# Deeper expert ring (8 to 12 slots): split down-projection buffer, relocated sums buffer, slot-row loads issued from the scalar queue

A Trainium2 kernel in raw Bass, reviewed for correctness before it was run.

## The reference

~~~python
import numpy as np
import jax
import jax.numpy as jnp
def _softmax(x, axis=-1):
    return jax.nn.softmax(x, axis=axis)
def _gelu(x):
    return jax.nn.gelu(x, approximate=True)
def _silu(x):
    return jax.nn.silu(x)
def _sigmoid(x):
    return jax.nn.sigmoid(x)
def _layernorm(x, axis=-1, eps=1e-05):
    m = jnp.mean(x, axis=axis, keepdims=True)
    v = jnp.var(x, axis=axis, keepdims=True)
    return (x - m) / jnp.sqrt(v + eps)
def _scatter_add(tgt, idx, src, axis=0):
    return tgt.at[idx].add(src)
def _segment_sum(src, seg, n):
    return jax.ops.segment_sum(src, seg, n)
kernel_name = 'mk_adaln_d1_jaxref_r8_17d791'
def setup_inputs(seed: int=0):
    np.random.seed(seed)
    _w = jnp.asarray
    def _L0_attn_setup():
        import jax, jax.numpy as jnp
        import numpy as np
        B, S, H = (2, 256, 256)
        NH, NKV, HD = (16, 8, 128)
        WINDOW = 128
        THETA = 100000.0
        def _rope(x, cos, sin):
            d2 = x.shape[-1] // 2
            x1, x2 = (x[..., :d2], x[..., d2:])
            c = cos[None, :, None, :]
            s = sin[None, :, None, :]
            return jnp.concatenate([x1 * c - x2 * s, x2 * c + x1 * s], axis=-1)
        def _causal_conv2(x, w):
            x_prev = jnp.pad(x, ((0, 0), (1, 0), (0, 0), (0, 0)))[:, :-1]
            return w[None, None, :, 0:1] * x_prev + w[None, None, :, 1:2] * x
        key = jax.random.key(seed)
        ks = jax.random.split(key, 5)
        hidden = jax.random.normal(ks[0], (B, S, H), jnp.float32)
        W_pack = jax.random.normal(ks[1], (H, NH * HD + 2 * NKV * HD), jnp.float32) * H ** (-0.5)
        W_o = jax.random.normal(ks[2], (NH * HD, H), jnp.float32) * (NH * HD) ** (-0.5)
        conv_k = jax.nn.softmax(jax.random.normal(ks[3], (NKV, 2), jnp.float32), axis=-1)
        conv_v = jax.nn.softmax(jax.random.normal(ks[4], (NKV, 2), jnp.float32), axis=-1)
        return {'hidden': hidden, 'W_pack': W_pack, 'W_o': W_o, 'conv_k': conv_k, 'conv_v': conv_v}
    _L0_attn_in = _L0_attn_setup()
    def _L0_ffn_setup():
        import jax, jax.numpy as jnp
        import numpy as np
        B, S, H = (2, 256, 256)
        E, K, F = (32, 4, 176)
        FS = 704
        EPS = 1e-06
        CAP = 128
        key = jax.random.key(seed)
        ks = jax.random.split(key, 10)
        s = 0.02
        return {'hidden_states': jax.random.normal(ks[0], (B, S, H), jnp.float32), 'w_norm': 1.0 + 0.02 * jax.random.normal(ks[1], (H,), jnp.float32), 'w_router': s * jax.random.normal(ks[2], (H, E), jnp.float32), 'w_gate': s * jax.random.normal(ks[3], (E, H, F), jnp.float32), 'w_up': s * jax.random.normal(ks[4], (E, H, F), jnp.float32), 'w_down': s * jax.random.normal(ks[5], (E, F, H), jnp.float32), 'sw_gate': s * jax.random.normal(ks[6], (H, FS), jnp.float32), 'sw_up': s * jax.random.normal(ks[7], (H, FS), jnp.float32), 'sw_down': s * jax.random.normal(ks[8], (FS, H), jnp.float32), 'w_shared_gate': s * jax.random.normal(ks[9], (H, 1), jnp.float32)}
    _L0_ffn_in = _L0_ffn_setup()
    _L0_c = _w((lambda *s: np.random.randn(*s).astype(np.float32) * 0.05)(8, 256))
    _L0_wmod = _w((lambda *s: np.random.randn(*s).astype(np.float32) * 0.05)(256, 6 * 256) * 256 ** (-0.5))
    _d = {'L0_attn_hidden': _L0_attn_in['hidden'], 'L0_attn_W_pack': _L0_attn_in['W_pack'], 'L0_attn_W_o': _L0_attn_in['W_o'], 'L0_attn_conv_k': _L0_attn_in['conv_k'], 'L0_attn_conv_v': _L0_attn_in['conv_v'], 'L0_ffn_w_norm': _L0_ffn_in['w_norm'], 'L0_ffn_w_router': _L0_ffn_in['w_router'], 'L0_ffn_w_gate': _L0_ffn_in['w_gate'], 'L0_ffn_w_up': _L0_ffn_in['w_up'], 'L0_ffn_w_down': _L0_ffn_in['w_down'], 'L0_ffn_sw_gate': _L0_ffn_in['sw_gate'], 'L0_ffn_sw_up': _L0_ffn_in['sw_up'], 'L0_ffn_sw_down': _L0_ffn_in['sw_down'], 'L0_ffn_w_shared_gate': _L0_ffn_in['w_shared_gate'], 'L0_c': _L0_c, 'L0_wmod': _L0_wmod}
    _x0 = _d['L0_attn_hidden']
    _d['L0_attn_hidden'] = jax.random.normal(jax.random.fold_in(jax.random.key(seed), 1), (8, 256, 256), dtype=_x0.dtype)
    del _x0
    return _d
def reference(L0_attn_hidden, L0_attn_W_pack, L0_attn_W_o, L0_attn_conv_k, L0_attn_conv_v, L0_ffn_w_norm, L0_ffn_w_router, L0_ffn_w_gate, L0_ffn_w_up, L0_ffn_w_down, L0_ffn_sw_gate, L0_ffn_sw_up, L0_ffn_sw_down, L0_ffn_w_shared_gate, L0_c, L0_wmod):
    def _L0_attn_ref(hidden, W_pack, W_o, conv_k, conv_v):
        import jax, jax.numpy as jnp
        import numpy as np
        B, S, H = (2, 256, 256)
        NH, NKV, HD = (16, 8, 128)
        WINDOW = 128
        THETA = 100000.0
        def _rope(x, cos, sin):
            d2 = x.shape[-1] // 2
            x1, x2 = (x[..., :d2], x[..., d2:])
            c = cos[None, :, None, :]
            s = sin[None, :, None, :]
            return jnp.concatenate([x1 * c - x2 * s, x2 * c + x1 * s], axis=-1)
        def _causal_conv2(x, w):
            x_prev = jnp.pad(x, ((0, 0), (1, 0), (0, 0), (0, 0)))[:, :-1]
            return w[None, None, :, 0:1] * x_prev + w[None, None, :, 1:2] * x
        b, s, _ = hidden.shape
        qkv = hidden @ W_pack
        q = qkv[..., :NH * HD].reshape(b, s, NH, HD)
        k = qkv[..., NH * HD:NH * HD + NKV * HD].reshape(b, s, NKV, HD)
        v = qkv[..., NH * HD + NKV * HD:].reshape(b, s, NKV, HD)
        inv_freq = 1.0 / THETA ** (jnp.arange(0, HD, 2, dtype=jnp.float32) / HD)
        freqs = jnp.outer(jnp.arange(s, dtype=jnp.float32), inv_freq)
        cos, sin = (jnp.cos(freqs), jnp.sin(freqs))
        q = _rope(q, cos, sin)
        k = _rope(k, cos, sin)
        k = _causal_conv2(k, conv_k)
        v = _causal_conv2(v, conv_v)
        group = NH // NKV
        k = jnp.repeat(k, group, axis=2)
        v = jnp.repeat(v, group, axis=2)
        scores = jnp.einsum('bqhd,bkhd->bhqk', q, k) / jnp.sqrt(jnp.float32(HD))
        i = jnp.arange(s)[:, None]
        j = jnp.arange(s)[None, :]
        mask = (j <= i) & (i - j < WINDOW)
        scores = jnp.where(mask[None, None], scores, jnp.finfo(scores.dtype).min)
        probs = jax.nn.softmax(scores, axis=-1)
        out = jnp.einsum('bhqk,bkhd->bqhd', probs, v).reshape(b, s, NH * HD)
        return out @ W_o
    def _L0_ffn_ref(hidden_states, w_norm, w_router, w_gate, w_up, w_down, sw_gate, sw_up, sw_down, w_shared_gate):
        import jax, jax.numpy as jnp
        import numpy as np
        B, S, H = (2, 256, 256)
        E, K, F = (32, 4, 176)
        FS = 704
        EPS = 1e-06
        CAP = 128
        inp = hidden_states
        xf = inp.astype(jnp.float32)
        var = jnp.mean(xf * xf, axis=-1, keepdims=True)
        x = (w_norm * (xf * jax.lax.rsqrt(var + EPS))).astype(inp.dtype)
        Bq, Sq, Hq = x.shape
        x = x.reshape(-1, Hq)
        T = Bq * Sq
        logits = x @ w_router
        probs = jax.nn.softmax(logits.astype(jnp.float32), axis=-1)
        w_topk, sel = jax.lax.top_k(probs, K)
        w_topk = w_topk.astype(x.dtype)
        flat_e = sel.reshape(-1)
        order = jnp.argsort(flat_e)
        sorted_e = flat_e[order]
        counts = jnp.zeros((E,), jnp.int32).at[flat_e].add(1)
        starts = jnp.cumsum(counts) - counts
        pos = jnp.arange(T * K) - starts[sorted_e]
        tok = order // K
        valid = pos < CAP
        dest = jnp.where(valid, pos, CAP)
        buf = jnp.zeros((E, CAP + 1, Hq), x.dtype).at[sorted_e, dest].set(x[tok])
        buf = buf[:, :CAP]
        g = jnp.einsum('ech,ehf->ecf', buf, w_gate)
        u = jnp.einsum('ech,ehf->ecf', buf, w_up)
        y = jnp.einsum('ecf,efh->ech', jax.nn.silu(g) * u, w_down)
        wv = w_topk.reshape(-1)[order] * valid.astype(x.dtype)
        gath = y[sorted_e, jnp.minimum(pos, CAP - 1)]
        out = jnp.zeros((T, Hq), x.dtype).at[tok].add(gath * wv[:, None])
        sh = jax.nn.silu(x @ sw_gate) * (x @ sw_up) @ sw_down
        sh = jax.nn.sigmoid(x @ w_shared_gate) * sh
        out = out + sh
        return inp + out.reshape(Bq, Sq, Hq)
    x = L0_attn_hidden
    mod = (_silu(L0_c) @ L0_wmod).reshape(L0_c.shape[0], 6, 1, -1)
    sa, ca, ga, sb, cb, gb = (mod[:, 0], mod[:, 1], mod[:, 2], mod[:, 3], mod[:, 4], mod[:, 5])
    ga = (2 * (ga >= 0) - 1) * jnp.maximum(jnp.abs(ga), 0.25)
    gb = (2 * (gb >= 0) - 1) * jnp.maximum(jnp.abs(gb), 0.25)
    h = _layernorm(x, axis=-1) * (1 + ca) + sa
    x = x + ga * _L0_attn_ref(h, L0_attn_W_pack, L0_attn_W_o, L0_attn_conv_k, L0_attn_conv_v)
    h = _layernorm(x, axis=-1) * (1 + cb) + sb
    x = x + gb * _L0_ffn_ref(h, L0_ffn_w_norm, L0_ffn_w_router, L0_ffn_w_gate, L0_ffn_w_up, L0_ffn_w_down, L0_ffn_sw_gate, L0_ffn_sw_up, L0_ffn_sw_down, L0_ffn_w_shared_gate)
    return x
_drawn_inputs = setup_inputs
def setup_inputs(seed=0):
    import zlib
    import numpy as np
    out = dict(_drawn_inputs(seed))
    spreads = {}
    factors = {'L0_attn_conv_k': 4.403,
     'L0_attn_conv_v': 4.121,
     'L0_ffn_w_norm': 8.0,
     'L0_ffn_w_router': 8.0,
     'L0_ffn_w_gate': 8.0,
     'L0_ffn_w_up': 8.0,
     'L0_ffn_w_down': 8.0,
     'L0_ffn_sw_gate': 8.0,
     'L0_ffn_sw_up': 8.0,
     'L0_ffn_sw_down': 8.0,
     'L0_ffn_w_shared_gate': 8.0}
    for name, (base, spread) in spreads.items():
        noise = np.random.default_rng([zlib.crc32(name.encode()), seed]).standard_normal(out[name].shape)
        drawn = base * np.exp(spread * noise) if base else spread * noise
        out[name] = jnp.asarray(drawn.astype(out[name].dtype))
    for name, factor in factors.items():
        out[name] = (out[name] * factor).astype(out[name].dtype)
    return out
~~~

## The kernel before

This version passed the check below.

Parts that the change does not touch are left out, as marked.

~~~python
from contextlib import ExitStack
import concourse.bass as bass
from concourse import mybir
F32 = mybir.dt.float32
F32R = mybir.dt.float32r
I32 = mybir.dt.int32
ALU = mybir.AluOpType
ACT = mybir.ActivationFunctionType
AXX = mybir.AxisListType.X
PN = 128
B, S, H = 8, 256, 256
HC = H // PN
NH, NKV, HD = 16, 8, 128
E, TOPK, F, CAP = 32, 4, 176, 128
FH = F // 2
FS = 704
FT = -(-FS // PN)
FB = (FT - 1) * PN
FR = FS - FB
NPAIR = B // 2
LAST = NPAIR - 1
TOK = 2 * S
TT = TOK // PN
GROUPS = NKV
UNITS = 4 * GROUPS
NU = UNITS * NPAIR
QKV = (NH + 2 * NKV) * HD
LN_EPS, RMS_EPS = 1e-5, 1e-6
ROPE_OF = {0: 0, 1: 1, 3: 2}
PROB_FLOOR = -87.34
SENTINEL, TAKEN = 1.0, -1000.0
SKIP = 2 * E * CAP
RING = 8
HALF = RING // 2
LCOL = 64
LEAD = 4
W_ORDER = (4, 0, 6, 1, 5, 2, 7, 3)
WC = QKV // 8
W_FREE = NU - UNITS // 2
SW_PARTS = 4
SWC = 2 * FS // SW_PARTS
NSUM = 3
ROW = H + E + 1
TOKEN = H + E
NQSW, NOT = 3, 4
def adaln_block(nc, x, w_pack, w_o, conv_k, conv_v, w_norm, w_router, w_gate, w_up, w_down, sw_gate, sw_up,
                sw_down, w_sgate, c_in, wmod, cos_t, sin_t, mask_t, ident_t, tri_t, ebase_t, out):
    ctx = ExitStack()
    with ctx:
        def sb(name, shape, dt=F32, where=ctx):
            return where.enter_context(nc.sbuf_tensor(name, shape, dt))
        def sem(name):
            return ctx.enter_context(nc.semaphore(name))
        mod_d = nc.dram_tensor("mod_rows", [B, 4 * H], F32, kind="Internal").ap()
        slots_d = nc.dram_tensor("slot_rows", [E * CAP, ROW], F32, kind="Internal").ap()
        acc_d = [nc.dram_tensor(f"expert_sum{i}", [B * S + PN, H], F32, kind="Internal").ap() for i in range(NSUM)]
        base_d = nc.dram_tensor("residual_rows", [B * S, H], F32, kind="Internal").ap()
        xnt_d = nc.dram_tensor("xn_transposed", [NPAIR, PN, 2, HC, TOK], F32, kind="Internal").ap()
        cosT = sb("cosT", [PN, S])
        sinT = sb("sinT", [PN, S])
# ... lines 61 to 79 left out
        carry = sb("carry", [PN, TT + 1, E])
        att = ExitStack()
        hT_hi = sb("hT_hi", [PN, 2, HC, TOK], F32R, att)
        hT_lo = sb("hT_lo", [PN, 2, HC, TOK], F32R, att)
# ... lines 84 to 91 left out
        vN = sb("vN", [PN, 2, TOK], F32, att)
        rows8 = ExitStack()
        c_sb = sb("c_sb", [B, H], F32, rows8)
        sc = sb("sc", [B, H], F32, rows8)
        rows8.close()
        prob = sb("prob", [PN, 2, 3 * PN], F32, att)
        pT = sb("pT", [PN, 2, 3 * PN], F32, att)
# ... lines 99 to 108 left out
        bcm = sb("bcm", [PN, 2, 4 * H], F32, att)
        mods = ExitStack()
        wm = sb("wm", [PN, HC, 6 * H], F32, mods)
        mod = sb("mod", [B, 4 * H], F32, mods)
        gabs = sb("gabs", [B, H], F32, mods)
        gsgn = sb("gsgn", [B, H], F32, mods)
        mods.close()
        xnT_hi = sb("xnT_hi", [PN, HC, TOK], F32R, att)
        xnT_lo = sb("xnT_lo", [PN, HC, TOK], F32R, att)
# ... lines 118 to 125 left out
        top8 = sb("top8", [PN, TT, 8], F32, att)
        key8 = sb("key8", [PN, TT, 8], F32, att)
        red = sb("red", [PN, 4, TT], F32, att)
        ex = sb("ex", [PN, TT, E], F32, att)
        chosen = sb("chosen", [PN, TT, E], F32, att)
        key = sb("key", [PN, TT, E], F32, att)
        late = sb("late", [PN, TT, TOPK], F32, att)
        sidx = sb("sidx", [PN, TT * TOPK], I32, att)
        zz2 = sb("zz2", [PN, TT, E + TOPK], F32, att)
        kept = sb("kept", [PN, TT, E], F32, att)
        proj_w = ExitStack()
        w_hi, w_lo, wraw = {}, {}, {}
        for j in W_ORDER:
            w_hi[j] = sb(f"w_hi{j}", [PN, HC, WC], F32R, proj_w)
            raws = ExitStack()
            wraw[j] = sb(f"wraw{j}", [PN, HC, WC], F32, raws)
            raws.close()
            w_lo[j] = sb(f"w_lo{j}", [PN, HC, WC], F32R, proj_w)
        proj_w.close()
        exps = ExitStack()
        sw_hi = sb("sw_hi", [PN, HC, 2 * FS], F32R, exps)
        sw_stack = ExitStack()
        swraw = sb("swraw", [PN, HC, 2 * FS], F32, sw_stack)
        sw_stack.close()
        sw_lo = sb("sw_lo", [PN, HC, 2 * FS], F32R, exps)
        rings = ExitStack()
        wgu = sb("wgu", [PN, RING, 2, HC, F], F32, rings)
        wd = sb("wd", [FH, RING, 2, H], F32, rings)
        rings.close()
        late_sums = sb("late_sums", [PN, NPAIR - 1, NSUM, TT, H], F32, exps)
        exps.close()
        att.close()
        xs_hi = sb("xs_hi", [PN, 2, HC, TOK], F32R)
        xs_lo = sb("xs_lo", [PN, 2, HC, TOK], F32R)
        hs = sb("hs", [PN, FT, TOK])
        sg2 = sb("sg2", [PN, 2, TOK])
        swd = sb("swd", [PN, FT, H])
        shrow = sb("shrow", [PN, NPAIR * TT, H])
        xe = sb("xe", [PN, RING, ROW])
        xeT = sb("xeT", [PN, 2, H])
        sgl = sb("sgl", [PN, 2, F])
        hh = sb("hh", [PN, 2, F])
        hhT = sb("hhT", [FH, 2, 2 * PN])
        ye = sb("ye", [PN, RING, H])
        slot_w = sb("slot_w", [PN, E])
        slot_token = sb("slot_token", [PN, E], I32)
        gball = sb("gball", [PN, B, H])
        fin = sb("fin", [PN, NPAIR, TT, H])
        first_sums = sb("first_sums", [PN, NSUM, TT, H])
        def sums(q, i):
            return first_sums[:, i, :, :] if q == 0 else late_sums[:, q - 1, i, :, :]
        def bank(name):
            return ctx.enter_context(nc.psum_tensor(name, [PN, 512], F32))
        PJ = [bank("PJ0"), bank("PJ1")]
        U = [bank("U0"), bank("U1"), bank("U2")]
        OUT = [bank("OUT0"), bank("OUT1")]
        XB = bank("XB")
        SC = (U[0], U[1])
        PT = (U[2], OUT[0])
        YE = (OUT[1], XB)
        DN = (OUT[1], U[2])
        def xnt_bank(p, b):
            return OUT[0] if (p, b) == (LAST, 1) else XB
        GU = ((PJ[0], PJ[1]), (U[0], U[1]))
        GU_FLUSH = (U[2], XB)
        def gu_banks(q, f):
            return GU_FLUSH if (q, f) == (0, 1) else GU[f % 2]
        ld_c, ld_ident, ld_wm, ld_xin, ld_xres, ld_bcm = sem("ld_c"), sem("ld_ident"), sem("ld_wm"), sem("ld_xin"), sem("ld_xres"), sem("ld_bcm")
        ld_wmr, ld_const, ld_wr, ld_wo = sem("ld_wmr"), sem("ld_const"), sem("ld_wr"), sem("ld_wo")
        ld_w = [sem(f"ld_w{j}") for j in range(8)]
        st_mod, st_zero, st_base, st_xnt, st_scat = sem("st_mod"), sem("st_zero"), sem("st_base"), sem("st_xnt"), sem("st_scat")
        silu_done, sct_ps, sct_done, mod_ps, rows_done, mod_done, modt_ps, modt_done = (
            sem(n) for n in ("silu_done", "sct_ps", "sct_done", "mod_ps", "rows_done", "mod_done", "modt_ps", "modt_done"))
        w_hi_done, w_lo_done, wr_hi_done, wr_lo_done, fills = (
            sem(n) for n in ("w_hi_done", "w_lo_done", "wr_hi_done", "wr_lo_done", "fills"))
        dve_own, act_own, pool_own = sem("dve_own"), sem("act_own"), sem("pool_own")
# ... lines 202 to 209 left out
        xnt_ps, xnt_hi_done, xnt_lo_done, lg_ps, z_done, ex_done, chosen_done, pos_ps, pos_used, route_done, probs_done, carried = (
            sem(n) for n in ("xnt_ps", "xnt_hi_done", "xnt_lo_done", "lg_ps", "z_done", "ex_done", "chosen_done", "pos_ps", "pos_used", "route_done", "probs_done", "carried"))
        ld_gu = [sem(f"ld_gu{i}") for i in range(HALF)]
        ld_wd = [sem(f"ld_wd{i}") for i in range(HALF)]
        ld_xe = [sem(f"ld_xe{i}") for i in range(HALF)]
        xe_ps, xe_done, told, gu_ps, sgl_done, hh_done, hh_ps, hht_done, ye_ps, ye_done = (
            sem(n) for n in ("xe_ps", "xe_done", "told", "gu_ps", "sgl_done", "hh_done", "hh_ps", "hht_done", "ye_ps", "ye_done"))
        ld_sw, ld_swd, ld_gb = sem("ld_sw"), sem("ld_swd"), sem("ld_gb")
        ld_xs = [sem("ld_xs0"), sem("ld_xs1")]
        ld_bas = [sem(f"ld_bas{q}") for q in range(NPAIR)]
        ld_sums = [sem(f"ld_sums{q}") for q in range(NPAIR)]
        st_acc = [sem(f"st_acc{i}") for i in range(NSUM)]
        st_accz = sem("st_accz")
        gated, based = sem("gated"), sem("based")
        st_out = [sem("st_out0"), sem("st_out1")]
        fin_done = [sem(f"fin_done{q}") for q in range(NPAIR)]
        sw_hi_done, sw_lo_done, sh_ps, sg2_done, hs_done, dn_ps, shrow_done = (
            sem(n) for n in ("sw_hi_done", "sw_lo_done", "sh_ps", "sg2_done", "hs_done", "dn_ps", "shrow_done"))
        class Chain:
            def __init__(self, eng, own):
# ... lines 230 to 234 left out
        W_FIRST = 3
        W_STEPS = (0, 3, 5, 8, 13)
        MOD_STEPS = (14, 17)
        def head_of(l):
            g = l // 4
            return (NH + g, 2 * g, NH + NKV + g, 2 * g + 1)[l % 4]
        def w_chunks(l):
            return W_ORDER.index(head_of(l) * HD // WC) + 1
        def x_pair(p):
            return x[bass.ds(p * TOK, TOK), :].rearrange("(t p) h -> p t h", p=PN)
        def rows(ap, row):
            return ap[bass.ds(row, PN), :]
        def both(ap):
            return ap.unsqueeze(1).broadcast_to([PN, 2, S])
        def pair3(ap):
            return ap.rearrange("p (b s) -> p b s", b=2)
        def rope_number(m):
            return 3 * (m // 4) + ROPE_OF[m % 4]
        def rope_buffer(m):
            g, r = m // 4, m % 4
            return kr[:, :] if r == 0 else qr[:, 0 if r == 1 else 1, g % 2, :]
        def later(n):
            return not isinstance(n, int) or n > 0
        def post_step(n):
            p, l = divmod(n, UNITS)
            return p - 1, l
        def next_step(n):
            p, l = divmod(n, UNITS)
            return p + 1, l
        STEPS = range(-LEAD, NU + 3)
        block = ctx.enter_context(nc.Block())
        @block.sync
        def _(sp):
# ... lines 268 to 288 left out
            sp.wait_ge(fills, 9)
            sp.dma_start(slots_d.rearrange("(s e) h -> s e h", e=E), blank[:, :].unsqueeze(1).broadcast_to([PN, E, ROW])).then_inc(st_zero, 16)
            sp.wait_ge(mod_done, 1)
            sp.dma_start(mod_d, mod[:, :]).then_inc(st_mod, 16)
# ... lines 293 to 309 left out
                sp.dma_start(d.rearrange("(a p) h -> p a h", p=PN),
                             blank[:, 0:H].unsqueeze(1).broadcast_to([PN, B * S // PN + 1, H])).then_inc(st_accz, 16)
            for p in range(NPAIR - 1):
                if p + 2 < NPAIR:
                    next_x(p + 2)
                if p == NPAIR - 2:
                    sp.wait_ge(pj_ps, W_FREE)
                    for at, tail, src in ((0, 2 * FB + FR, sw_gate), (FB, 2 * FB, sw_up)):
                        cols = src.rearrange("(c p) f -> p c f", p=PN)
                        sp.dma_start(swraw[:, :, at:at + FB], cols[:, :, 0:FB]).then_inc(ld_sw, 16)
                        sp.dma_start(swraw[:, :, tail:tail + FR], cols[:, :, FB:FS]).then_inc(ld_sw, 16)
                pair_stores(p)
                pair_loads(p + 1)
            def shared_inputs(q):
                for dst, part in ((xs_hi, 0), (xs_lo, 1)):
                    sp.dma_start(dst[:, q % 2, :, :].bitcast(F32), xnt_d[q, :, part, :, :]).then_inc(ld_xs[q % 2], 16)
            sp.wait_ge(pj_ps, NU)
            sp.wait_ge(st_xnt, 32 * 2)
            shared_inputs(0)
            shared_inputs(1)
            def gate_up_weights(e, i):
                two = slice(2 * i, 2 * i + 2)
                for g, src in enumerate((w_gate, w_up)):
                    sp.dma_start(wgu[:, two, g, :, :].rearrange("p e c f -> p e (c f)"),
                                 src[bass.ds(e, 2), :, :].rearrange("a (p c) f -> p a (c f)", p=PN)).then_inc(ld_gu[i], 16)
            def down_weights(e, i):
                two = slice(2 * i, 2 * i + 2)
                sp.dma_start(wd[:, two, :, :].rearrange("p e c h -> p e (c h)"),
                             w_down[bass.ds(e, 2), :, :].rearrange("a (p c) h -> p a (c h)", p=FH)).then_inc(ld_wd[i], 16)
            sp.wait_ge(y_ps, 2 * NPAIR)
            sp.dma_start(swd[:, 0:FT - 1, :], sw_down[0:(FT - 1) * PN, :].rearrange("(t p) h -> p t h", p=PN)).then_inc(ld_swd, 16)
            sp.dma_start(swd[0:FS - (FT - 1) * PN, FT - 1, :], sw_down[(FT - 1) * PN:FS, :]).then_inc(ld_swd, 16)
            for i in range(HALF):
                sp.wait_ge(sh_ps, i + 2)
                gate_up_weights(2 * i, i)
                down_weights(2 * i, i)
            pair_stores(LAST)
            sp.wait_ge(sh_ps, FT)
            shared_inputs(2)
            def slot_rows(e, i):
                sp.dma_start(xe[:, 2 * i:2 * i + 2, :], slots_d.rearrange("(s e) h -> s e h", e=E)[:, e:e + 2, :]).then_inc(ld_xe[i], 16)
            def residual(q):
                sp.dma_start(fin[:, q, :, :], base_d[q * TOK:(q + 1) * TOK, :].rearrange("(t p) h -> p t h", p=PN)).then_inc(ld_bas[q], 16)
            sp.wait_ge(st_base, 16 * NPAIR)
            sp.wait_ge(st_xnt, 32 * NPAIR)
            sp.wait_ge(lg_ps, NPAIR)
            sp.dma_start(gball[:, :, :], mod_d[:, 3 * H:4 * H].partition_broadcast(PN)).then_inc(ld_gb, 16)
            for q in range(NPAIR):
                residual(q)
            sp.wait_ge(st_scat, 16 * NPAIR * TT * TOPK)
            for i in range(HALF):
                slot_rows(2 * i, i)
            sp.wait_ge(sh_ps, 2 * FT)
            shared_inputs(3)
            for e in range(RING, E, 2):
                i = (e // 2) % HALF
                sp.wait_ge(xe_ps, e + 2 - RING)
                sp.wait_ge(told, (e - RING) // 2 + 1)
                slot_rows(e, i)
                sp.wait_ge(gu_ps, e + 2 - RING)
                gate_up_weights(e, i)
                sp.wait_ge(ye_ps, e + 2 - RING)
                down_weights(e, i)
            for i in range(NSUM):
                sp.wait_ge(st_acc[i], 16 * len(range(i, E, NSUM)))
            for q in (0, LAST, 1, 2):
                for i in range(NSUM):
                    sp.dma_start(sums(q, i), acc_d[i][q * TOK:(q + 1) * TOK, :].rearrange("(t p) h -> p t h", p=PN)).then_inc(ld_sums[q], 16)
            for q in range(LAST):
                sp.wait_ge(fin_done[q], 1)
                sp.dma_start(out[q * TOK:(q + 1) * TOK, :].rearrange("(t p) h -> p t h", p=PN), fin[:, q, :, :]).then_inc(st_out[0], 16)
            sp.wait_ge(st_out[0], 16 * LAST)
            sp.wait_ge(st_out[1], 16 * TT)
        @block.scalar
        def _(act):
            own = Chain(act, act_own)
            act.dma_start(cosT[:, :], cos_t).then_inc(ld_const, 16)
            act.dma_start(sinT[:, :], sin_t).then_inc(ld_const, 16)
            act.wait_ge(ld_c, 16)
            act.activation(sc[:, :], c_sb[:, :], ACT.Silu).then_inc(silu_done, 1)
            act.preload_act_table_set("natural_log_exp_and_others")
            for dst, src in ((mask[:, :], mask_t), (tri[:, :], tri_t),
                             (ebase[:, :], ebase_t), (wnorm[:, :], w_norm.partition_broadcast(PN)),
                             (cwk[:, :], conv_k.rearrange("g t -> (g t)").partition_broadcast(PN)),
                             (cwv[:, :], conv_v.rearrange("g t -> (g t)").partition_broadcast(PN))):
                act.dma_start(dst, src).then_inc(ld_const, 16)
# ... lines 396 to 413 left out
            def project(m):
# ... lines 415 to 417 left out
                if r == 2:
                    if m >= 4:
                        act.wait_ge(pj_dve, m - 3)
                    act.activation(v0[:, :, 1:S + 1], pair3(bank[:, :]), ACT.Copy,
                                   scale=cwv[:, 2 * (G % GROUPS):2 * (G % GROUPS) + 1]).then_inc(pj_act, 1)
                    return
                rope = rope_number(m)
                if rope >= NQSW:
# ... lines 426 to 467 left out
            def post_xnt(p, b):
                act.wait_ge(xnt_ps, 2 * p + (b + 1))
                if b == 0 and p > 0:
                    act.wait_ge(st_xnt, 32 * p)
                    act.wait_ge(lg_ps, p)
# ... lines 473 to 478 left out
            def hooks(n):
                p, l = post_step(n)
                q, _ = next_step(n)
                if n < 0 or n >= NU:
                    return
                if l == 4 and q < NPAIR:
                    prepare_norm(q)
                if l == 5 and p >= 0:
                    post_std(p, 0, 2)
                if q < NPAIR:
# ... lines 489 to 492 left out
                if p >= 0:
# ... lines 494 to 499 left out
                    if l == 22:
                        post_exp(p)
                if p == LAST - 1 and l in (16, 18, 19, 20):
                    shared_high((16, 18, 19, 20).index(l))
            def shared_high(k):
# ... lines 505 to 519 left out
            for n in STEPS:
                if 0 <= n - 1 < NU and n % 4 == 1:
                    v_rows(n // 4)
                if 0 <= n + 3 < NU:
# ... lines 524 to 526 left out
                if 0 <= n - 1 < NU:
                    transposed(n - 1)
                if n % 4 == 2 and n + 2 < NU:
                    k_tap((n + 2) // 4)
                if n in W_STEPS:
# ... lines 532 to 534 left out
                if n == 11:
                    act.wait_ge(ld_wr, 32)
                    act.activation(wr_hi[:, :, :], wr[:, :, :], ACT.Copy).then_inc(wr_hi_done, 1)
                hooks(n)
            def silu_of(q, f):
                act.wait_ge(sh_ps, FT * q + (f + 1))
                if f >= 2 or later(q):
                    act.wait_ge(hs_done, FT * q + (f - 1))
                gate, up = gu_banks(q, f)
                if f < FT - 1:
                    act.activation(sg2[:, f % 2, :], gate[:, :], ACT.Silu).then_inc(sg2_done, 1)
                else:
                    act.activation(sg2[0:FR, f % 2, :], up[FR:2 * FR, :], ACT.Silu).then_inc(sg2_done, 1)
            def shared_rows(q, t):
                act.wait_ge(dn_ps, TT * q + (t + 1))
                act.activation(shrow[:, TT * q + t, :], DN[t % 2][:, 0:H], ACT.Copy, scale=sgate[:, q, t:t + 1]).then_inc(shrow_done, 1)
            def expert_slot(n):
                if 0 <= n - 1 < E:
                    act.wait_ge(gu_ps, n)
                    if n - 1 >= 2:
                        act.wait_ge(hh_done, n - 2)
                    act.activation(sgl[:, (n - 1) % 2, :], SC[(n - 1) % 2][:, 0:F], ACT.Silu).then_inc(sgl_done, 1)
                if 0 <= n - 2 < E:
                    act.wait_ge(hh_ps, n - 1)
                    if n - 2 >= 2:
                        act.wait_ge(ye_ps, n - 3)
                    act.activation(hhT[:, (n - 2) % 2, :], PT[(n - 2) % 2][0:FH, 0:2 * PN], ACT.Copy).then_inc(hht_done, 1)
            silu_of(0, 0)
            silu_of(0, 1)
            silu_of(0, 2)
            act.preload_act_table_set("natural_log_exp_and_others")
            post_std(LAST, 0, 2)
            silu_of(0, 3)
            post_squares(LAST, 0)
            post_squares(LAST, 1)
            act.preload_act_table_set("natural_log_exp_and_others")
            post_rms(LAST)
            silu_of(0, 4)
            silu_of(0, 5)
            post_xnt(LAST, 0)
            post_xnt(LAST, 1)
            shared_rows(0, 0)
            post_exp(LAST)
            for t in range(1, TT):
                shared_rows(0, t)
            for f in range(FT):
                silu_of(1, f)
            for t in range(TT):
                shared_rows(1, t)
            for n in range(E + 3):
                expert_slot(n)
            for q in range(2, NPAIR):
                for f in range(FT):
                    silu_of(q, f)
            for t in range(TT):
# ... lines 590 to 592 left out
        def _(pool):
# ... lines 594 to 605 left out
            def rope(m):
                if m % 4 == 2:
                    return
                n = rope_number(m)
                pool.wait_ge(pj_act, m + 1)
# ... lines 611 to 615 left out
            def scatter(p, c):
                if c == 0:
                    pool.wait_ge(probs_done, p + 1)
                    pool.wait_ge(route_done, p + 1)
                pool.indirect_dma_start(out=slots_d, out_offset=bass.IndirectOffsetOnAxis(ap=sidx[:, c:c + 1], axis=0),
                                        in_=xn[:, p % 2, c // TOPK, :], in_offset=None, bounds_check=E * CAP - 1,
                                        oob_is_err=False).then_inc(st_scat, 16)
# ... lines 623 to 627 left out
            def of_rows(b, part):
                return bcm[:, b, part * H:(part + 1) * H].unsqueeze(1).broadcast_to([PN, 2, H])
            def post_base(p, b):
                h = h2[:, 2 * b:2 * b + 2, :]
# ... lines 632 to 634 left out
            FIRST_SCATTER = 26
            SCATTERS = {}
            at, c = FIRST_SCATTER, 0
            while c < TT * TOPK:
                for _ in range(2 if at % 4 == 3 and at % UNITS not in (3, 15, 19) else 1):
                    if c < TT * TOPK:
                        SCATTERS.setdefault(at, []).append(c)
                        c += 1
                at += 1
            def hooks(n):
                p, l = post_step(n)
                if p >= 0 and n < NU:
                    if l == 3:
                        post_x1(p, 0)
# ... lines 649 to 668 left out
            for i, c in enumerate(rest):
                if i < 2:
                    pool.wait_ge(ot_done, NU - 1 + i)
                else:
                    pool.wait_ge(sh_ps, min(i, FT))
                scatter(LAST - 1, c)
            post_base(LAST, 0)
            post_base(LAST, 1)
            PRODUCT = {4: 1, 6: 2, 7: 3, 9: 4, 10: 5, 12: 6}
            TILE = {2: 0, 13: 1, 15: 2}
            for c in range(TT * TOPK):
                if c in PRODUCT:
                    pool.wait_ge(sh_ps, FT + PRODUCT[c])
                if c in TILE:
                    pool.wait_ge(dn_ps, TT + TILE[c])
                scatter(LAST, c)
            def add_rows(e):
                pool.wait_ge(ye_done, e + 1)
                if e >= NSUM:
                    pool.wait_ge(st_acc[e % NSUM], 16 * (e // NSUM))
                pool.indirect_dma_start(out=acc_d[e % NSUM], out_offset=bass.IndirectOffsetOnAxis(ap=slot_token[:, e:e + 1], axis=0),
                                        in_=ye[:, e % RING, :], in_offset=None, bounds_check=B * S + PN - 1,
                                        oob_is_err=True, compute_op=ALU.add).then_inc(st_acc[e % NSUM], 16)
            def gate_of(q):
                return gball[:, 2 * q:2 * q + 2, :].unsqueeze(2).broadcast_to([PN, 2, 2, H])
            def batches(ap):
                return ap.rearrange("p (b t) h -> p b t h", b=2)
            def with_shared(q):
                rows_q = shrow[:, TT * q:TT * (q + 1), :]
# ... lines 698 to 701 left out
                pool.tensor_tensor(fin[:, q, :, :], fin[:, q, :, :], rows_q, ALU.add).then_inc(based, 1)
            pool.wait_ge(st_accz, 16 * NSUM)
            for e in range(E):
                add_rows(e)
# ... lines 706 to 709 left out
            def combine(q):
                a = sums(q, 0)
                pool.wait_ge(ld_sums[q], 16 * NSUM)
                for i in range(1, NSUM):
                    own(pool.tensor_tensor(a, a, sums(q, i), ALU.add))
                own(pool.tensor_tensor(batches(a), batches(a), gate_of(q), ALU.mult))
                f = fin[:, q, :, :]
                if q == 1:
                    pool.tensor_tensor(f, f, a, ALU.add).then_inc(fin_done[q], 1)
                else:
                    pool.wait_ge(ld_bas[q], 16)
                    own(pool.tensor_tensor(f, f, a, ALU.add))
# ... lines 722 to 726 left out
        def _(dve):
# ... lines 728 to 977 left out
            def hidden(q, f):
                fw = min(PN, FS - f * PN)
                dve.wait_ge(sg2_done, FT * q + (f + 1))
                if f == 0 and later(q):
                    dve.wait_ge(dn_ps, TT * q)
# ... lines 983 to 1008 left out
            def expert_slot(n):
                if n < E:
                    dve.wait_ge(xe_ps, n + 1)
                    if n >= 2:
                        dve.wait_ge(gu_ps, n - 1)
                    dve.tensor_copy(xeT[:, n % 2, :], PJ[n % 2][:, 0:H]).then_inc(xe_done, 1)
                    if n % 2 == 0:
                        i = n % RING
                        flat = xe[:, :, :].rearrange("p i r -> p (i r)")
                        at = i * ROW + H + n
                        dve.wait_ge(ld_xe[i // 2], 16 * (n // RING + 1))
                        dve.tensor_copy(slot_w[:, n:n + 2], flat[:, at:at + ROW + 2:ROW + 1])
                        dve.tensor_copy(slot_token[:, n:n + 2], xe[:, i:i + 2, TOKEN]).then_inc(told, 1)
                if 0 <= n - 1 < E:
                    dve.wait_ge(sgl_done, n)
# ... lines 1024 to 1027 left out
                if 0 <= n - 3 < E:
                    e = n - 3
                    dve.wait_ge(ye_ps, e + 1)
                    dve.wait_ge(told, e // 2 + 1)
                    if e >= RING:
                        dve.wait_ge(st_acc[(e - RING) % NSUM], 16 * ((e - RING) // NSUM + 1))
                    dve.tensor_scalar(ye[:, e % RING, :], YE[e % 2][:, 0:H], slot_w[:, e:e + 1], None, ALU.mult).then_inc(ye_done, 1)
            def combine(q, step):
                a = sums(q, 0)
                if step < NSUM - 1:
                    if step == 0:
                        dve.wait_ge(ld_sums[q], 16 * NSUM)
                    own(dve.tensor_tensor(a, a, sums(q, step + 1), ALU.add))
                elif step == NSUM - 1:
# ... lines 1042 to 1080 left out
        def _(pe):
# ... lines 1082 to 1168 left out
            def output(n):
                p, l = divmod(n, UNITS)
                head, b = 2 * (l // 4) + (l % 4) // 2, l % 2
                pe.wait_ge(ot_done, n + 1)
                if l < 2 and p > 0:
                    pe.wait_ge(yg_done, 2 * (p - 1) + (b + 1))
                for t in range(2):
                    last = pe.matmul(OUT[b][:, t * H:(t + 1) * H], oT[:, n % NOT, t * PN:(t + 1) * PN], wo[:, head, :],
                                     start=(head == 0 and t == 0), stop=(head == NH - 1), skip_group_check=True)
                if head == NH - 1:
                    last.then_inc(y_ps, 1)
            def post_xnt(p, b):
                pe.wait_ge(xn_done, 2 * p + (b + 1))
                if b == 1 and p < LAST:
                    pe.wait_ge(xnt_lo_done, 2 * p + 1)
                if b == 0 and p == LAST:
                    pe.wait_ge(hs_done, 2)
                for c in range(HC):
# ... lines 1187 to 1207 left out
            def hooks(n):
# ... lines 1209 to 1211 left out
                if q < NPAIR:
# ... lines 1213 to 1215 left out
                    if l == 11:
                        pe.wait_ge(ht_used, HC * q + 1)
                        prepare_t(q, 1, XB)
                if p < 0 and l in MOD_STEPS:
                    pe.wait_ge(vn_done, v_out)
                    mod_rows(MOD_STEPS.index(l))
# ... lines 1222 to 1238 left out
            def gate_up(q, f):
                if f == 0:
                    pe.wait_ge(ld_xs[q % 2], 32 * (q // 2 + 1))
                if f >= 2 or later(q):
                    pe.wait_ge(hs_done, FT * q + (f - 1))
                gate, up = gu_banks(q, f)
                for off, bk in ((f * PN, gate), (FB + f * PN, up)) if f < FT - 1 else ((2 * FB, up),):
                    cols = slice(off, off + PN)
                    last = halves(bk[:, :], HC,
                                  ((lambda c: sw_hi[:, c, cols], lambda c: sw_lo[:, c, cols]),
                                   (lambda c: xs_hi[:, q % 2, c, :], lambda c: xs_lo[:, q % 2, c, :])))
                last.then_inc(sh_ps, 1)
            def down(q, t):
                if t == 0:
                    pe.wait_ge(hs_done, FT * (q + 1) - 1)
                if t >= 2 or later(q):
                    pe.wait_ge(shrow_done, TT * q + (t - 1))
                for f in range(FT):
                    fw = min(PN, FS - f * PN)
                    if t == 0 and f == FT - 1:
                        pe.wait_ge(hs_done, FT * (q + 1))
                    last = pe.matmul(DN[t % 2][:, 0:H], hs[0:fw, f, t * PN:(t + 1) * PN], swd[0:fw, f, :],
                                     start=(f == 0), stop=(f == FT - 1))
                last.then_inc(dn_ps, 1)
            for n in STEPS:
# ... lines 1264 to 1292 left out
            def expert_slot(n):
                if n < E:
                    if n % 2 == 0:
                        pe.wait_ge(ld_xe[(n // 2) % HALF], 16 * (n // RING + 1))
                    if n >= 2:
                        pe.wait_ge(xe_done, n - 1)
                    for c in range(HC):
                        last = pe.transpose(PJ[n % 2][:, c * PN:(c + 1) * PN], xe[:, n % RING, c:H:HC], ident[:, :])
                    last.then_inc(xe_ps, 1)
                if 0 <= n - 1 < E:
                    e, i = n - 1, (n - 1) % RING
                    pe.wait_ge(xe_done, e + 1)
                    if e % 2 == 0:
                        pe.wait_ge(ld_gu[i // 2], 32 * (e // RING + 1))
                    if e >= 2:
                        pe.wait_ge(hh_done, e - 1)
                    for c in range(HC):
                        last = pe.matmul(SC[e % 2][:, 0:2 * F].rearrange("p (g f) -> p g f", g=2), xeT[:, e % 2, c * PN:(c + 1) * PN], wgu[:, i, :, c, :],
                                         start=(c == 0), stop=(c == HC - 1))
                    last.then_inc(gu_ps, 1)
                if 0 <= n - 2 < E:
                    e = n - 2
                    pe.wait_ge(hh_done, e + 1)
                    if e >= 2:
                        pe.wait_ge(hht_done, e - 1)
                    for c in range(2):
                        last = pe.transpose(PT[e % 2][0:FH, c * PN:(c + 1) * PN], hh[:, e % 2, c:F:2], ident[:, :])
                    last.then_inc(hh_ps, 1)
                if 0 <= n - 3 < E:
                    e, i = n - 3, (n - 3) % RING
                    pe.wait_ge(hht_done, e + 1)
                    if e % 2 == 0:
                        pe.wait_ge(ld_wd[i // 2], 16 * (e // RING + 1))
                    if e >= 2:
                        pe.wait_ge(ye_done, e - 1)
                    for c in range(2):
                        last = pe.matmul(YE[e % 2][:, 0:H], hhT[:, e % 2, c * PN:(c + 1) * PN], wd[:, i, c, :],
                                         start=(c == 0), stop=(c == 1))
                    last.then_inc(ye_ps, 1)
            gate_up(0, 2)
            pe.wait_ge(ot_done, NU)
            for f in range(3, FT):
                gate_up(0, f)
            post_xnt(LAST, 0)
            pe.wait_ge(yg_done, 2 * NPAIR)
            post_xnt(LAST, 1)
            pe.wait_ge(ld_swd, 32)
            down(0, 0)
            post_logits(LAST)
            down(0, 1)
            post_prefix(LAST)
            down(0, 2)
            down(0, 3)
            for f in range(FT):
                gate_up(1, f)
            for t in range(TT):
                down(1, t)
            for n in range(E + 3):
                if n == 1:
                    pe.wait_ge(hs_done, 2 * FT)
                if n == 2:
                    pe.wait_ge(pos_used, NPAIR)
                    pe.wait_ge(shrow_done, 2 * TT)
                expert_slot(n)
            for q in range(2, NPAIR):
                for f in range(FT):
                    gate_up(q, f)
                if q == 2:
# ... lines 1361 to 1363 left out
_INS = ['L0_attn_hidden', 'L0_attn_W_pack', 'L0_attn_W_o', 'L0_attn_conv_k', 'L0_attn_conv_v', 'L0_ffn_w_norm',
        'L0_ffn_w_router', 'L0_ffn_w_gate', 'L0_ffn_w_up', 'L0_ffn_w_down', 'L0_ffn_sw_gate', 'L0_ffn_sw_up',
        'L0_ffn_sw_down', 'L0_ffn_w_shared_gate', 'L0_c', 'L0_wmod']
_OUTS = [((B, S, H), 'float32')]
def _constants():
# ... lines 1369 to 1376 left out
    return [_np.concatenate([cos, cos], axis=0), _np.concatenate([-sin, sin], axis=0),
            _np.where(allowed, f(0.0), f(-3.0e38)).astype(f), _np.eye(PN, dtype=f), (i < j).astype(f),
            _np.tile((_np.arange(E) * CAP + 1).astype(f), (PN, 1))]
def kernel(**inputs):
# ... lines 1381 to 1387 left out
    for n, a in enumerate(host):
# ... lines 1389 to 1392 left out
        args.append(nc.dram_tensor(name, a.shape, _mybir.dt.from_np(a.dtype), kind="ExternalInput").ap())
    out = nc.dram_tensor("out_0_dram", (B * S, H), _mybir.dt.float32, kind="ExternalOutput").ap()
    adaln_block(nc, *args, out)
    r = _run(nc, [arrays], core_ids=[0])
    return r.results[0]["out_0_dram"].reshape(B, S, H)
~~~

## The change

The change lets the expert phase prefetch further ahead by growing the ring of expert weights, slot rows and outputs from 8 to 12 slots. SBUF is tight, so the down-projection ring is split into `wd_a` beside `wgu` and `wd_b` after `fin`. `first_sums`, needed only at the end, now shares the address of `xe`. Reloads of `xe` move from the sync queue to the scalar queue, so they no longer sit behind the weight reloads.

~~~diff
--- before.py
+++ after.py
@@ -29,9 +29,10 @@
 ROPE_OF = {0: 0, 1: 1, 3: 2}
 PROB_FLOOR = -87.34
 SENTINEL, TAKEN = 1.0, -1000.0
 SKIP = 2 * E * CAP
-RING = 8
+RING = 12
+WD_A = 8
 HALF = RING // 2
 LCOL = 64
 LEAD = 4
 W_ORDER = (4, 0, 6, 1, 5, 2, 7, 3)
@@ -149,9 +150,9 @@
         sw_stack.close()
         sw_lo = sb("sw_lo", [PN, HC, 2 * FS], F32R, exps)
         rings = ExitStack()
         wgu = sb("wgu", [PN, RING, 2, HC, F], F32, rings)
-        wd = sb("wd", [FH, RING, 2, H], F32, rings)
+        wd_a = sb("wd_a", [FH, WD_A, 2, H], F32, rings)
         rings.close()
         late_sums = sb("late_sums", [PN, NPAIR - 1, NSUM, TT, H], F32, exps)
         exps.close()
         att.close()
@@ -160,8 +161,11 @@
         hs = sb("hs", [PN, FT, TOK])
         sg2 = sb("sg2", [PN, 2, TOK])
         swd = sb("swd", [PN, FT, H])
         shrow = sb("shrow", [PN, NPAIR * TT, H])
+        sums_at = ExitStack()
+        first_sums = sb("first_sums", [PN, NSUM, TT, H], F32, sums_at)
+        sums_at.close()
         xe = sb("xe", [PN, RING, ROW])
         xeT = sb("xeT", [PN, 2, H])
         sgl = sb("sgl", [PN, 2, F])
         hh = sb("hh", [PN, 2, F])
@@ -170,9 +174,11 @@
         slot_w = sb("slot_w", [PN, E])
         slot_token = sb("slot_token", [PN, E], I32)
         gball = sb("gball", [PN, B, H])
         fin = sb("fin", [PN, NPAIR, TT, H])
-        first_sums = sb("first_sums", [PN, NSUM, TT, H])
+        wd_b = sb("wd_b", [FH, RING - WD_A, 2, H])
+        def down_of(i, n=1):
+            return wd_a[:, i:i + n, :, :] if i < WD_A else wd_b[:, i - WD_A:i - WD_A + n, :, :]
         def sums(q, i):
             return first_sums[:, i, :, :] if q == 0 else late_sums[:, q - 1, i, :, :]
         def bank(name):
             return ctx.enter_context(nc.psum_tensor(name, [PN, 512], F32))
@@ -333,15 +339,15 @@
                     sp.dma_start(wgu[:, two, g, :, :].rearrange("p e c f -> p e (c f)"),
                                  src[bass.ds(e, 2), :, :].rearrange("a (p c) f -> p a (c f)", p=PN)).then_inc(ld_gu[i], 16)
             def down_weights(e, i):
                 two = slice(2 * i, 2 * i + 2)
-                sp.dma_start(wd[:, two, :, :].rearrange("p e c h -> p e (c h)"),
+                sp.dma_start(down_of(2 * i, 2).rearrange("p e c h -> p e (c h)"),
                              w_down[bass.ds(e, 2), :, :].rearrange("a (p c) h -> p a (c h)", p=FH)).then_inc(ld_wd[i], 16)
             sp.wait_ge(y_ps, 2 * NPAIR)
             sp.dma_start(swd[:, 0:FT - 1, :], sw_down[0:(FT - 1) * PN, :].rearrange("(t p) h -> p t h", p=PN)).then_inc(ld_swd, 16)
             sp.dma_start(swd[0:FS - (FT - 1) * PN, FT - 1, :], sw_down[(FT - 1) * PN:FS, :]).then_inc(ld_swd, 16)
             for i in range(HALF):
-                sp.wait_ge(sh_ps, i + 2)
+                sp.wait_ge(sh_ps, min(i + 2, FT))
                 gate_up_weights(2 * i, i)
                 down_weights(2 * i, i)
             pair_stores(LAST)
             sp.wait_ge(sh_ps, FT)
@@ -362,11 +368,8 @@
             sp.wait_ge(sh_ps, 2 * FT)
             shared_inputs(3)
             for e in range(RING, E, 2):
                 i = (e // 2) % HALF
-                sp.wait_ge(xe_ps, e + 2 - RING)
-                sp.wait_ge(told, (e - RING) // 2 + 1)
-                slot_rows(e, i)
                 sp.wait_ge(gu_ps, e + 2 - RING)
                 gate_up_weights(e, i)
                 sp.wait_ge(ye_ps, e + 2 - RING)
                 down_weights(e, i)
@@ -558,8 +561,14 @@
                     act.wait_ge(hh_ps, n - 1)
                     if n - 2 >= 2:
                         act.wait_ge(ye_ps, n - 3)
                     act.activation(hhT[:, (n - 2) % 2, :], PT[(n - 2) % 2][0:FH, 0:2 * PN], ACT.Copy).then_inc(hht_done, 1)
+                if n % 2 == 1 and n - 1 + RING < E:
+                    e = n - 1 + RING
+                    i = (e // 2) % HALF
+                    act.wait_ge(xe_ps, e + 2 - RING)
+                    act.wait_ge(told, (e - RING) // 2 + 1)
+                    act.dma_start(xe[:, 2 * i:2 * i + 2, :], slots_d.rearrange("(s e) h -> s e h", e=E)[:, e:e + 2, :]).then_inc(ld_xe[i], 16)
             silu_of(0, 0)
             silu_of(0, 1)
             silu_of(0, 2)
             act.preload_act_table_set("natural_log_exp_and_others")
@@ -1325,9 +1334,9 @@
                         pe.wait_ge(ld_wd[i // 2], 16 * (e // RING + 1))
                     if e >= 2:
                         pe.wait_ge(ye_done, e - 1)
                     for c in range(2):
-                        last = pe.matmul(YE[e % 2][:, 0:H], hhT[:, e % 2, c * PN:(c + 1) * PN], wd[:, i, c, :],
+                        last = pe.matmul(YE[e % 2][:, 0:H], hhT[:, e % 2, c * PN:(c + 1) * PN], down_of(i)[:, 0, c, :],
                                          start=(c == 0), stop=(c == 1))
                     last.then_inc(ye_ps, 1)
             gate_up(0, 2)
             pe.wait_ge(ot_done, NU)
~~~

## The check

The check is the build for the chip, then a run in the instruction-level simulator with its race detector on. The run must end, and the outputs must be finite and agree with the reference within bounds. The ways it can end:

A. it passes
B. a data race: two accesses to the same memory (SBUF, PSUM or DRAM) that nothing orders, a PSUM bank conflict among them
C. a semaphore race: a wait that different increments can meet, or an increment or clear that is not ordered with a wait and can change what the wait sees
D. deadlock or hang: instructions wait on each other for ever, whether the build finds the cycle, the simulator stops, or the run times out
E. NaN or inf turns up in an output or on the way
F. wrong values: finite, but they differ from the reference by more than the check allows
G. a read of memory that was never written or still holds another tile's data, or an access out of bounds
H. the build refuses the kernel: no space, an operand or instruction that the hardware rules do not allow, or a check of the builder such as low-precision accumulation
I. the chip stops the program with an error

## The review, before the run

Allocation is a stack: `att.close()` rewinds, so everything from `xs_hi` on reuses the bytes of the attention and routing tensors. Safety therefore depends on when each tensor is first written.

**Ring counts.** `HALF` is 6, and the pair of experts `e` uses semaphore `(e // 2) % 6`.
- Experts 0, 12 and 24 share slot 0. PE waits `ld_xe` at 16, 32, 48 and `ld_gu` at 32, 64, 96, which matches the loads. The short last lap (24 to 31) is covered by `e // RING + 1`.
- `ld_xe` now has two issuers, but ACT's reload follows `xe_ps` and `told`, which follow SP's load. No wait can be met by the wrong increment.

**ACT reload.** At odd `n`, ACT waits `xe_ps >= n + 1` and `told >= (n - 1) // 2 + 1`. PE and DVE produce both without needing a later ACT slot, so there is no cycle. Both readers of `xe` are covered. The scatter into `slots_d` is ordered through SP's first load and PE.

**`ye`.** The `st_acc` wait for `e - RING` names the right chain.

**`slot_w` gather.** The largest `at` is 10·289+256+22 = 3168. With the stop at +291 this is 3459, inside 3468.

**`down_of`.** Pairs 0–3 fall in `wd_a` and pairs 4–5 in `wd_b`. No pair straddles, and shapes agree.

**`first_sums` over `xe`.** It takes 12288 of 13872 bytes. It is loaded after all `st_acc`, hence after every read of `xe`. Safe.

**SP order.** `pair_stores(LAST)` now follows `sh_ps >= 6` instead of 5. Nothing visible before `gate_up(0, 5)` needs those stores.

**`wgu`, `wd_a`.** They run from the end of `att` +22528 to +72704, over dead projection weights and then fresh space. `late_sums` covers them only after the experts finish.

**`wd_b`, the doubtful place.** Bytes from the start of `att`:
- the tensors through `shrow` end at 55296 and `xe` at 69168;
- `ye` ends at 88368 and `gball` at 96816;
- `fin` ends at 113200;
- `wd_b` occupies 113200–121392.

The first loads of `wd_b` are iterations 4 and 5 of the prefetch loop. They are gated only by `y_ps` and `sp.wait_ge(sh_ps, min(i + 2, FT))`, that is `sh_ps >= 6`, and sit ahead of `pair_stores(LAST)`.

At that point PE has only finished `gate_up(0, 5)`. `post_xnt(LAST, ...)`, `post_logits(LAST)`, routing, `post_base(LAST, ...)` and the last scatters can all still be ahead. So `bcm`, `xnT_hi`/`xnT_lo`, `h2`, `xn`, `sidx`, `top8` through `kept` are live.

The tail of `att` is `bcm` (8192), `xnT_hi` and `xnT_lo` (8192), the unlisted lines 118–125 (X bytes), then `top8` through `kept` (about 3072). For `wd_b` to lie below `bcm`, `att` must be at least 121392+19456+X = 140848+X bytes. With 72704 more above it, that is 213552 before counting the persistent tensors. The Trainium skill's "SBUF — State Buffer" page gives about 208 KiB usable, or 212992. It cannot fit.

If `att` ends below 121392 instead, `wd_b` cuts into `sw_hi`, which `gate_up` reads for q = 1 to 3. Either way `wd_b` shares bytes with something live. The only escape is 8 KiB of dead scratch in lines 118–125, which looks like post-phase storage.

The existing code shows the rule. `gball` and `fin` load only after `st_base`, `st_xnt` and `lg_ps` are complete, and `xe` only after all `st_scat`. The old `first_sums`, in this neighbourhood, was loaded after every expert. The early `wd_b` load has no such wait. The DMA write and the last pair's later accesses are unordered, which the race detector should report before values are compared.

`fin` also moves up by 8720 bytes and still loads before the scatters finish, so it may newly reach `xn`.

**Numerics.** Arithmetic is unchanged.

Least trusted: the `wd_b` placement combined with its early load.

A 13%, B 72%, C 1%, D 2%, E 1%, F 4%, G 2%, H 5%, I 0%.

Forecast: B

## The result

The version failed with a data race.

~~~text
RaceCondition: Single-core race (core 0)
WRITE(wd_b) without proper synchronization with prior op READ(xn) that updates st_scat to 640, but this WRITE only waited on st_scat >= 512. Both are SDMA packets (numbered per (queue, engine) ring, over the whole run, in the order their producers registered them): prior is packets on SWDGE queue 0 (qPoolDynamic) engines 0,1,2,3,4,5,6,7,8,9,10,11,12,13,14,15 (#39 on engine 0); current is packets on HWDGE queue of SP (qSPDynamicHW) engines 0,1,2,3,4,5,6,7,8,9,10 (#69 on engine 0): different DMA queues, and nothing but a waited semaphore orders packets across queues. Remedy: wait the earlier DMA [cut]
Prior Instruction I-2871 :  PL DMACopy out=[dt.float32@slot_rows_set:[[289, 4096], [1, 289]]] in=[dt.float32@xn_set+289:[[2312, 128], [1, 289]], dt.int32@sidx_set+7:[[16, 128], [1, 1]], R[Pool_val_4095_2869]] queue=qPoolDynamic mode=Copy oob_is_err=False cce_op=AluOpType.bypass single_packet=False ant_dge_precooked=False  update:S[st_scat]+=16
Current Instruction I-149 :  SP DMACopy out=[dt.float32@wd_b_set:[[2048, 88], [512, 2], [1, 512]]] in=[dt.float32@in_9_dram_set+360448:[[512, 88], [45056, 2], [1, 512]]] queue=qSPDynamicHW mode=Copy oob_is_err=True cce_op=AluOpType.bypass single_packet=False ant_dge_precooked=True  update:S[ld_wd4]+=16
~~~

## The repair

A later version passed the same check. Against the failing version:

~~~diff
--- before.py
+++ after.py
@@ -155,33 +155,33 @@
         rings.close()
         late_sums = sb("late_sums", [PN, NPAIR - 1, NSUM, TT, H], F32, exps)
         exps.close()
         att.close()
         xs_hi = sb("xs_hi", [PN, 2, HC, TOK], F32R)
         xs_lo = sb("xs_lo", [PN, 2, HC, TOK], F32R)
         hs = sb("hs", [PN, FT, TOK])
         sg2 = sb("sg2", [PN, 2, TOK])
         swd = sb("swd", [PN, FT, H])
+        wd_b = sb("wd_b", [FH, RING - WD_A, 2, H])
         shrow = sb("shrow", [PN, NPAIR * TT, H])
+        gball = sb("gball", [PN, B, H])
+        fin = sb("fin", [PN, NPAIR, TT, H])
         sums_at = ExitStack()
         first_sums = sb("first_sums", [PN, NSUM, TT, H], F32, sums_at)
         sums_at.close()
         xe = sb("xe", [PN, RING, ROW])
         xeT = sb("xeT", [PN, 2, H])
         sgl = sb("sgl", [PN, 2, F])
         hh = sb("hh", [PN, 2, F])
         hhT = sb("hhT", [FH, 2, 2 * PN])
         ye = sb("ye", [PN, RING, H])
         slot_w = sb("slot_w", [PN, E])
         slot_token = sb("slot_token", [PN, E], I32)
-        gball = sb("gball", [PN, B, H])
-        fin = sb("fin", [PN, NPAIR, TT, H])
-        wd_b = sb("wd_b", [FH, RING - WD_A, 2, H])
         def down_of(i, n=1):
             return wd_a[:, i:i + n, :, :] if i < WD_A else wd_b[:, i - WD_A:i - WD_A + n, :, :]
         def sums(q, i):
             return first_sums[:, i, :, :] if q == 0 else late_sums[:, q - 1, i, :, :]
         def bank(name):
             return ctx.enter_context(nc.psum_tensor(name, [PN, 512], F32))
         PJ = [bank("PJ0"), bank("PJ1")]
         U = [bank("U0"), bank("U1"), bank("U2")]
         OUT = [bank("OUT0"), bank("OUT1")]
~~~

## Which parts matter

Each of these was run through the same check:

- only the part of the repair at lines 164 to 165 (from `shrow = sb("shrow", [PN, NPAIR * TT, H])`) of the failing version: was refused by the build ("ValueError: Tensor name 'gball' already used (TensorDebugInfo(tensor_name='gball', format='NHC', shape=VecI64([128, 8, 256]))) /   line 1407, in kernel: adaln_block(nc, *args, out) /   line 179, in adaln_block: gball = sb("gball", [PN, B, H])")

## Why

**The lines.** The fault lies in where `wd_b` is allocated and when it is first loaded. `wd_b = sb("wd_b", [FH, RING - WD_A, 2, H])` is the last tensor after `att.close()`. At the sizes printed, without padding, it covers bytes 113200 to 121392 counted from the start of `att`. Its first fill comes from the prefetch loop, behind `sp.wait_ge(sh_ps, min(i + 2, FT))`.

The current instruction updates `ld_wd4`, so it is iteration i = 4. Its source offset 360448 is 8 × 45056, which is expert 8. Its wait is `min(6, 6)`, so `sh_ps >= 6`: PE has finished `gate_up(0, 5)`.

**The conflicting read.** The prior instruction reads `sidx_set+7` and `xn_set+289`. That is `scatter(p, 7)` with p even, reading `xn[:, p % 2, 1, :]`. It brings `st_scat` to 640 = 40 × 16. Each pair has `TT * TOPK` = 16 scatters, so number 40 is pair 2 (`LAST - 1`), c = 7.

The write was ordered only after `st_scat` 512, the scatters of pairs 0 and 1. SP's full wait, `sp.wait_ge(st_scat, 16 * NPAIR * TT * TOPK)` = 1024, stands further down, before `slot_rows`. `sh_ps` does not help. Pool waits on `sh_ps` to pace some scatters, but no wait shown makes one of the six products behind `sh_ps >= 6` wait for a scatter's DMA to complete. In the old version `wd` lay wholly in `rings`, and the tensor at the end, `first_sums`, was loaded only after every `st_acc`.

**The repair.** It moves `wd_b` to 38912–47104, where the start of `shrow` used to be. It also moves `gball` and `fin` below `xe`, to 63488–88064. Bytes 108848–121392 then belong to `ye`, `slot_w` and `slot_token`.

DVE writes those only after `ld_xe` (`slot_w`, `slot_token`) or after `told`, which follows `ld_xe` (`ye`). The first `ld_xe` follows SP's wait for 1024. For `xn` this is a true order, so the repair removes the reported race and does not merely silence the check. That the new places of `wd_b`, `gball` and `fin` are ordered too rests on the pass, since earlier owners of those bytes are in lines left out. No wait was added.

**Which lines matter.** The one part run alone stopped at "Tensor name 'gball' already used". It shows only that the insertion of `gball` and `fin` needs the later deletion.

By arithmetic, moving `wd_b` alone would put `fin` at 105008–121392. That covers the same bytes, and `fin` loads before the `st_scat` wait. The move of `gball` and `fin` therefore appears necessary too (not run). All changed lines belong to this one reordering.

**Not settled.** The address of `xn` is in lines left out. If the report compares exact bytes and nothing is padded, `xn` starts between about 110888 and 116140. It is not settled:
- whether the failing version's `fin`, ending at 113200, also touched `xn`;
- which wait supplied the 512;
- whether the i = 5 load raced as well.

## On a chip

Yes, it could do harm: if the weights of experts 8 and 9 land in `xn` before the scatter has read it, token rows in `slots_d` would silently hold weights. The Trainium skill's page "DMA: Bandwidth & Descriptors" says that only a completion semaphore orders DMAs across engines. How often the timing would actually collide is shown by nothing here.

## The review in hindsight

The forecast was right. The deciding step was to lay out the tensors after `att.close()` in bytes, find `wd_b` at 113200–121392, and set its gate `sh_ps >= 6` against scatters that no wait covers. The comparison with `gball`, `fin` and `xe`, which each load behind a stronger wait, pointed to the missing order. `xn` and `sidx` were on the list of live tensors.

One statement was too narrow: "The DMA write and the last pair's later accesses are unordered". The reported read is scatter 40, which belongs to pair 2, one before the last. The `rest` loop with `scatter(LAST - 1, c)` and SP's late wait for 1024, the only `st_scat` wait printed on that queue, suggested that pair 2's scatters are not covered either. The victim could not be fixed by address, because the allocation of `xn` is in lines left out.

The side remark that `fin` "may newly reach `xn`" was neither confirmed nor refuted by the report. The repair did move `fin` down.

## What to carry to other kernels

When buffers share bytes through a stack of scopes, growing or moving one tensor shifts the tensors allocated after it while its scope is open, so recompute the offsets and name the earlier owner of each range. Then compare the first write of each tensor with the completion of the old owner's last access. A DMA on another queue that reads the old bytes counts until it is known complete, as by a wait on its own semaphore. Where space is short, put tensors that are filled early over bytes that die early, and put those written only behind the strong wait over bytes that die late.
